# A change to a kernel

A Trainium2 kernel in raw Bass. Each change is traced through the code before it is run; then its result is given, and at the end why.

## The inputs

The reference program's inputs, by name, type and shape:

~~~text
x: float32 [4, 512, 512]
ctx_2048: float32 [4, 512, 512]
mask_1x1xSxS2_fc1: float32 [1, 1, 512, 512]
mask_Bx1xSxS2_ff1: float32 [4, 1, 512, 512]
mask_BxS2_bf1: bool [4, 512]
L0_xattn_ln1_s: float32 [512]
L0_xattn_ln1_b: float32 [512]
L0_xattn_w_qkv: float32 [512, 1536]
L0_xattn_b_qkv: float32 [1536]
L0_xattn_w_ao: float32 [512, 512]
L0_xattn_b_ao: float32 [512]
L0_xattn_ln2_s: float32 [512]
L0_xattn_ln2_b: float32 [512]
L0_xattn_w_q: float32 [512, 512]
L0_xattn_b_q: float32 [512]
L0_xattn_w_kv: float32 [512, 1024]
L0_xattn_b_kv: float32 [1024]
L0_xattn_w_co: float32 [512, 512]
L0_xattn_b_co: float32 [512]
L0_xattn_ln3_s: float32 [512]
L0_xattn_ln3_b: float32 [512]
L0_xattn_w1: float32 [512, 2048]
L0_xattn_b1: float32 [2048]
L0_xattn_w2: float32 [2048, 512]
L0_xattn_b2: float32 [512]
L1_xattn_ln1_w: float32 [512]
L1_xattn_ln1_b: float32 [512]
L1_xattn_q_w: float32 [512, 512]
L1_xattn_q_b: float32 [512]
L1_xattn_k_w: float32 [512, 512]
L1_xattn_k_b: float32 [512]
L1_xattn_v_w: float32 [512, 512]
L1_xattn_v_b: float32 [512]
L1_xattn_cproj_w: float32 [512, 512]
L1_xattn_cproj_b: float32 [512]
L1_xattn_ln2_w: float32 [512]
L1_xattn_ln2_b: float32 [512]
L1_xattn_fc_w: float32 [512, 2048]
L1_xattn_fc_b: float32 [2048]
L1_xattn_proj_w: float32 [2048, 512]
L1_xattn_proj_b: float32 [512]
~~~

## The kernel

This version passes the check below. Parts that the changes do not touch are left out, as marked.

~~~python
import concourse.bass as bass
from concourse import mybir
from contextlib import ExitStack
P = 128
B, S, D = 4, 512, 512
HEADS, HD = 16, 32
HID = 4 * D
KT = D // P
TT = S // P
G = P // HD
NG = HEADS // G
EPS = 1e-5
SCALE = HD ** -0.5
MASKED = 1.7014118346046923e38
ITEMS = NG * TT * G
S_BANKS, T_BANKS, U_RING, PT_RING = 2, 2, 4, 5
LAG_T = 3
LAG_AV = LAG_T + 2
LAG_NORM = LAG_AV + KT + 1
STEPS = ITEMS + LAG_NORM + 1
UP = HID // 2 // P
SLOTS = 4
# ... lines 23 to 28 stand in the diff
V_AT = [ITEMS + at for at in (3, 5, 9, 10)]
# ... lines 30 to 36 stand in the diff
        return
    engine.wait_ge(sem, value)
def alone(engine, held):
    engine.sem_inc(held, 1)
class Phase:
    pass
class Counts:
# ... lines 44 to 47 left out
    def add(self, name, n):
        self.at[name] = self[name] + n
def xattn_program(nc, ins, out):
# ... lines 51 to 67 left out
        ph = Phase()
        ph.kind, ph.src, ph.dst, ph.weights = kind, src, dst, weights
        ph.ln, ph.bq, ph.bk, ph.bv, ph.out_bias = ln, bq, bk, bv, bo
        ph.attention, ph.cross = True, kind != "self"
        ph.tiles = 2 * TT if ph.cross else TT
        ph.pro_jobs = ph.tiles + 2 + TT
        ph.resid_src = src
        phases.append(ph)
    def mlp_phase(half, src, resid_src, dst, weights, ln, b1, b2):
        ph = Phase()
        ph.kind, ph.src, ph.resid_src, ph.dst, ph.weights = "mlp", src, resid_src, dst, weights
        ph.ln, ph.b1, ph.half, ph.out_bias = ln, b1, half, b2
        ph.attention, ph.cross = False, False
        ph.tiles = TT
        ph.pro_jobs = TT
# ... lines 83 to 105 left out
    for ph in phases:
        names = list(ph.ln) + ([ph.bq[0], ph.bk[0], ph.bv[0]] if ph.attention else [ph.b1])
        for name in names:
            if name not in vec_at:
                vec_at[name] = vec_cols
# ... lines 111 to 118 stand in the diff
        ph.nxt = phases[index + 1] if index + 1 < len(phases) else None
        ph.base = {k: counts[k] for k in names}
        ph.job0, ph.dfree0 = job, dfree
        nxt_jobs = ph.nxt.pro_jobs if ph.nxt else 0
        if ph.attention:
            ph.jobs = 2 * (NG - 1) + ph.pro_jobs + TT
            ph.dfrees = ph.jobs
            counts.add("item", B * ITEMS)
            counts.add("tentry", B * (ITEMS + NG))
            counts.add("group", B * NG)
            counts.add("qk", B * NG)
            counts.add("enc", B * TT * ph.cross)
            counts.add("mask", {"self": TT, "cross": B * TT, "keys": B}[ph.kind])
        else:
            ph.jobs = UP + TT + TT
            ph.dfrees = 2 * TT
            counts.add("afree", B * UP)
            counts.add("h", B * UP)
        job += B * ph.jobs - ph.pro_jobs + nxt_jobs
        dfree += B * ph.dfrees - ph.pro_jobs + nxt_jobs
# ... lines 139 to 146 stand in the diff
    ctx = ExitStack()
    with ctx:
        def sb(name, shape, dt=f32):
            return ctx.enter_context(nc.sbuf_tensor(name, shape, dt))
        def sem(name):
            return ctx.enter_context(nc.semaphore(name))
        w_hi = sb("w_hi", [P, SLOTS, KT, D], f32r)
        w_lo = sb("w_lo", [P, SLOTS, KT, D], f32r)
        xin = sb("xin", [P, 2, D])
# ... lines 156 to 159 left out
        q_stack = sb("q_stack", [P, 2, G, S], f32r)
        k_stack = sb("k_stack", [P, 2, G, S], f32r)
# ... lines 162 to 176 left out
        mask = sb("mask", [P, TT, S])
        maskadd = sb("maskadd", [P, TT, S])
        mask_u8 = mask[:, TT - 1, 0:P].bitcast(u8)
        res = sb("res", [P, 2, D])
        y32_of = {True: res[:, :, :].rearrange("p s (k q) -> p s k q", q=P),
                  False: mask[:, 0:2, :].rearrange("p s (k q) -> p s k q", q=P)}
        obias = sb("obias", [P, D])
# ... lines 184 to 213 left out
        job_done = sem("job_done")
        job_freed = sem("job_freed")
# ... lines 216 to 226 left out
        rspread_done = sem("rspread_done")
        ctx_done = sem("ctx_done")
        ctx_hi_done = sem("ctx_hi_done")
# ... lines 230 to 238 stand in the diff
            return t[bass.ds(b * S + tt * P, P), :]
        def vec(name, c):
            return vecs[:, vec_at[name] + c:vec_at[name] + c + 1]
        def t_entry(n):
            j = n // (TT * G)
            return n + sum(1 for jj in range(NG) if n > rb_item(jj))
        def rb_item(j):
            return min((j + 1) * TT * G - 1 + LAG_AV - LAG_T, ITEMS - 1)
        def rb_entry(j):
            return rb_item(j) + j + 1
        def rb_step(j):
            return (j + 1) * TT * G - 1 + LAG_AV
# ... lines 251 to 267 stand in the diff
            return ([("up", m) for m in range(UP)] + pro[0:2] + [("down", 0), ("down", 1)] + pro[2:4]
                    + [("down", 2), ("down", 3)] + pro[4:] + tail)
        def mlp_freed(ph, b, order, l):
# ... lines 271 to 273 left out
            if order[l][0] == "up":
                return True, b * UP + (ph.base["afree"] + l + 1)
            return False, d0 + (ph.dfree0 + sum(1 for kind, _ in order[:l + 1] if kind != "up"))
        def raw_of(ph, piece):
            shared = ph.index and phases[ph.index - 1].attention and piece < 3 * KT
            return (w_raw_qk if shared else w_raw)[:, piece % RAW, :]
        @block.sync
        def _(sp):
            def load_tile(to, tile, rep, before):
                ph, b = to
                if before is not None:
                    sp.wait_ge(job_done, rep + before)
                    alone(sp, sp_held)
                s = tile % 2
                src = ph.src if tile < TT else ctx_in
                sp.dma_start(xin[:, s, :], dram_rows(src, b, tile % TT)).then_inc(x_loaded[s], 16)
            def stack(ph, b, j, which, freed):
                st = (q_stack, k_stack)[which]
                sp.wait_ge(job_freed, freed)
                alone(sp, sp_held)
                places = ((0, qk_hi), (1, qk_lo), (2, qk_hi)) if which == 0 else ((0, qk_hi), (1, qk_hi), (2, qk_lo))
                for g in range(G):
                    for r, part in places:
# ... lines 297 to 315 stand in the diff
            def load_out_bias(ph):
                sp.dma_start(obias[:, :], ins[ph.out_bias].rearrange("(a n) -> a n", a=1).broadcast_to([P, D]))\
                    .then_inc(bias_loaded, 16)
            def load_mask(to, qt):
                sp.dma_start(mask[:, qt, :], dram_rows(mask_shared if to[0].kind == "self" else mask_batch, to[1], qt))\
# ... lines 321 to 341 stand in the diff
                        if n == LOAD_AT[tile]:
                            load_tile(to, tile, rep, None if tile < 2 else kp + tile - 1)
                    for qt in range(TT):
                        if to[0].kind == "cross" and n == group3 + G * qt + 5:
                            sp.wait_ge(scores_read, b * ITEMS + (ph.base["item"] + group3 + G * (qt + 1)))
                            alone(sp, sp_held)
                            load_mask(to, qt)
                    if to[0].kind == "keys" and n == group3 + 5:
                        sp.wait_ge(mask_done, b + (ph.base["mask"] + 1))
                        alone(sp, sp_held)
                        load_keys(to)
# ... lines 353 to 365 stand in the diff
                def freed(job):
                    return mlp_freed(ph, b, order, order.index(job))[1]
                def tile(t):
                    load_tile(to, t, rep, None if t < 2 else k + order.index(("tile", t - 2)) + 1)
                sp.wait_ge(job_done, rep + (k + 1))
                alone(sp, sp_held)
# ... lines 372 to 376 left out
                load_res(ph, b, 0)
                load_res(ph, b, 1)
# ... lines 379 to 381 left out
                store(ph, b, 0, freed(("down", 0)))
# ... lines 383 to 396 left out
            first = phases[0]
# ... lines 398 to 413 left out
        def _(pool):
# ... lines 415 to 419 left out
            def weight_low(ph, piece):
                slot, kt = divmod(piece, KT)
                pool.wait_ge(w_hi_done, ph.base["weight"] + piece + 1)
                nc.gpsimd.tensor_tensor(w_lo[:, slot, kt, :], raw_of(ph, piece), w_hi[:, slot, kt, :].bitcast(f32),
                                        ALU.subtract).then_inc(w_lo_done, 1)
            def ln_power(ph, b, t):
                n = b * TT + (ph.base["tile_ln"] + t + 1)
                pool.wait_ge(ln_mom, n)
                alone(pool, pool_held)
                nc.gpsimd.tensor_scalar(rstd[:, t % 2, 0:1], moments[:, t % 2, 1:2], EPS, None, ALU.add).then_inc(ln_eps, 1)
                pool.wait_ge(ln_eps, n)
                nc.gpsimd.tensor_tensor(rstd[:, t % 2, 1:2], rstd[:, t % 2, 0:1], minus_half[:, :], ALU.pow).then_inc(ln_rstd, 1)
            def y_low(ph, b, t, y32):
                pool.wait_ge(y_hi_done, b * TT + (ph.base["tile_ln"] + t + 1))
                nc.gpsimd.tensor_tensor(yT_lo[:, :, t * P:(t + 1) * P], y32[:, t % 2, :, :],
                                        yT_hi[:, :, t * P:(t + 1) * P].bitcast(f32), ALU.subtract).then_inc(y_lo_done, 1)
            def spread(ph, b, j):
                group = b * NG + (ph.base["group"] + j)
                pool.wait_ge(rinv_done, group + 1)
                ge(pool, ctx_lo_done, group)
                if ph.index == 0 and j == 0:
                    pool.wait_ge(vec_turned, 1)
                alone(pool, pool_held)
# ... lines 443 to 453 stand in the diff
                        if n == LN_AT[t] + 3:
                            y_low(*to, t, y32_of[True])
                    for j in range(NG):
                        if n == rb_step(j) - 1:
# ... lines 458 to 466 stand in the diff
                fresh = to and to[0] is not ph
                if to:
                    ln_power(*to, 0)
# ... lines 470 to 488 left out
            first = phases[0]
# ... lines 490 to 496 left out
            for ph in phases:
                if ph.out_bias:
                    pool.wait_ge(bias_loaded, 16 * (ph.base["bias"] + 1))
                bodies(pool, ph, attention_body if ph.attention else mlp_body)
        @block.tensor
        def _(pe):
# ... lines 503 to 507 left out
            def bank_free(ph, rep, k):
                ge(pe, job_freed, rep + (k - 1 + freed_dd(ph)))
            def transposes(k, slot):
# ... lines 511 to 513 left out
                ins_.then_inc(job_done, 1)
            def ln_job(ph, b, t, k):
                pe.wait_ge(ln_norm, b * TT + (ph.base["tile_ln"] + t + 1))
                transposes(k, t % 2)
            def enc_job(ph, b, t, k):
                s = t % 2
                pe.wait_ge(x_loaded[s], 16 * (b * (ph.tiles // 2) + (ph.base[f"x{s}"] + TT // 2 + t // 2 + 1)))
                transposes(k, s)
            def weights_ready(ph, slot):
                pe.wait_ge(w_lo_done, ph.base["weight"] + KT * (slot + 1))
            def y_ready(ph, b):
                pe.wait_ge(y_lo_done, b * TT + (ph.base["tile_ln"] + TT))
# ... lines 526 to 530 left out
            def v_job(ph, tt, k):
                hi, lo = (encT_hi, encT_lo) if ph.cross else (yT_hi, yT_lo)
                t = slice(tt * P, (tt + 1) * P)
                for kt in range(KT):
                    last = three(job_bank_of(k)[:, :], (hi[:, kt, t], lo[:, kt, t]),
                                 (w_hi[:, 2, kt, :], w_lo[:, 2, kt, :]), kt == 0, kt == KT - 1)
                last.then_inc(job_done, 1)
            def qk_job(ph, j, which, k, parts=range(KT)):
                for kt in parts:
                    last = qk_part(ph, j, which, k, kt)
                    if kt == KT - 1:
                        last.then_inc(job_done, 1)
# ... lines 543 to 547 left out
            def scores(ph, b, n):
                j, r = divmod(n, TT * G)
                qt, g = divmod(r, G)
                group = b * NG + (ph.base["qk"] + j)
                if r == 0:
                    for which in range(2):
                        pe.wait_ge(stacked[which], 16 * 3 * G * (group + 1))
                if n >= S_BANKS:
                    done = rowmin_done if ph.kind == "keys" else scores_read
                    pe.wait_ge(done, b * ITEMS + (ph.base["item"] + n - S_BANKS + 1))
                mm(score_bank[n % S_BANKS][:, :], q_stack[0:3 * HD, j % 2, g, qt * P:(qt + 1) * P],
                   k_stack[0:3 * HD, j % 2, g, :], start=True, stop=True).then_inc(scores_done, 1)
            def trans_bank_free(ph, b, e):
                if e >= T_BANKS:
                    pe.wait_ge(trans_read, b * (ITEMS + NG) + (ph.base["tentry"] + e - T_BANKS + 1))
            def transpose_item(ph, b, n):
                e = t_entry(n)
                pe.wait_ge(exp_done, b * ITEMS + (ph.base["item"] + n + 1))
                trans_bank_free(ph, b, e)
                for kt in range(KT):
                    last = nc.tensor.transpose(trans_bank[e % T_BANKS][:, kt * P:(kt + 1) * P],
                                               probs[:, n % U_RING, kt * P:(kt + 1) * P], ident[:, :])
                last.then_inc(trans_done, 1)
            def values(ph, b, step, rep, k):
                for kt in range(KT):
# ... lines 573 to 577 left out
                    if kt == 0:
                        if m == 0:
                            pe.wait_ge(job_freed, rep + (k + freed_dd(ph)))
                        if r == 0 and j >= 2:
                            pe.wait_ge(ctx_done, b * NG + (ph.base["group"] + j - 1))
                        pe.wait_ge(trans_read, b * (ITEMS + NG) + (ph.base["tentry"] + t_entry(m) + 1))
                    product = mm(av_bank[j % 2][HD * g:HD * (g + 1), qt * P:(qt + 1) * P],
                                 v_sb[:, kt, j * P + HD * g:j * P + HD * (g + 1)], pT[:, m % PT_RING, kt, :],
                                 start=kt == 0, stop=kt == KT - 1)
                    if kt == KT - 1:
                        product.then_inc(av_done, 1)
            def reciprocals(ph, b, j):
                e = rb_entry(j)
                pe.wait_ge(rspread_done, b * NG + (ph.base["group"] + j + 1))
                trans_bank_free(ph, b, e)
                for qt in range(TT):
# ... lines 594 to 610 stand in the diff
                    if n < ITEMS:
                        scores(ph, b, n)
                    if 0 <= n - LAG_T < ITEMS:
                        transpose_item(ph, b, n - LAG_T)
                    values(ph, b, n, rep, k)
# ... lines 616 to 627 stand in the diff
                                        y_ready(*to)
                                    else:
                                        pe.wait_ge(job_freed, rep + (kp + to[0].tiles + dd))
                                    if to[0] is not ph:
                                        weights_ready(to[0], which)
                                bank_free(ph, rep, kq)
                            if jj < NG:
                                qk_job(ph, jj, which, kq, parts)
                            else:
                                qk_job(to[0], 0, which, kq, parts)
                    for tile in range(to[0].tiles):
                        if n == TILE_AT[tile]:
                            bank_free(ph, rep, kp + tile)
                            prologue_tile(*to, tile, kp + tile)
                    for tt in range(TT):
                        if to[0].attention and n == V_AT[tt]:
                            if to[0] is not ph:
                                weights_ready(to[0], 2)
# ... lines 646 to 656 stand in the diff
                y_ready(ph, b)
                for l, (kind, n) in enumerate(order):
                    by_act, freed = mlp_freed(ph, b, order, l - 2)
                    pe.wait_ge(job_freed_act if by_act else job_freed, freed)
                    if kind == "up":
                        if n % KT == 0:
                            weights_ready(ph, n // KT)
                        c = slice((n % KT) * P, (n % KT + 1) * P)
                        for kt in range(KT):
                            end = three(job_bank_of(k + l)[:, :], (w_hi[:, n // KT, kt, c], w_lo[:, n // KT, kt, c]),
                                        (yT_hi[:, kt, :], yT_lo[:, kt, :]), kt == 0, kt == KT - 1)
                        end.then_inc(job_done, 1)
                    elif kind == "tile":
                        prologue_tile(*to, n, k + l)
                    elif kind == "down":
# ... lines 672 to 679 left out
                        end.then_inc(job_done, 1)
# ... lines 681 to 683 left out
                    else:
                        if n == 0:
                            y_ready(*to)
                        if n == 1:
                            pe.wait_ge(job_freed, mlp_freed(ph, b, order, order.index(("tile", to[0].tiles - 1)))[1])
# ... lines 689 to 693 left out
            first = phases[0]
# ... lines 695 to 708 left out
        def _(dve):
            def ln_moments(ph, b, t):
                s = t % 2
                n = b * TT + (ph.base["tile_ln"] + t + 1)
                dve.wait_ge(x_loaded[s], 16 * (b * (ph.tiles // 2) + (ph.base[f"x{s}"] + t // 2 + 1)))
                nc.vector.bn_stats(stats[:, s, :], xin[:, s, :]).then_inc(ln_stats, 1)
# ... lines 715 to 717 left out
            def ln_normalise(ph, b, t):
                s = t % 2
                dve.wait_ge(ln_rstd, b * TT + (ph.base["tile_ln"] + t + 1))
                nc.vector.tensor_scalar(xin[:, s, :], xin[:, s, :], moments[:, s, 0:1], rstd[:, s, 1:2],
                                        ALU.subtract, ALU.mult).then_inc(ln_norm, 1)
            def ln_scale(ph, b, t, done, bank_, y32):
                dve.wait_ge(job_done, done)
                if t >= 2:
                    dve.wait_ge(y_lo_done, b * TT + (ph.base["tile_ln"] + t - 1))
# ... lines 727 to 729 left out
                op.then_inc(job_freed, 1)
            def enc_low(ph, b, t, k):
                dve.wait_ge(enc_hi_done, b * TT + (ph.base["enc"] + t + 1))
                ts = slice(t * P, (t + 1) * P)
                nc.vector.tensor_tensor(encT_lo[:, :, ts], job_bank_of(k)[:, :].rearrange("p (k q) -> p k q", q=P),
                                        encT_hi[:, :, ts].bitcast(f32), ALU.subtract).then_inc(job_freed, 1)
            def qk_low(ph, b, j, which, k):
                name, c = (ph.bq, ph.bk)[which]
                dve.wait_ge(qk_hi_done, 2 * (b * NG + (ph.base["qk"] + j)) + (which + 1))
                nc.vector.scalar_tensor_tensor(out=qk_lo[:, which, :], in0=job_bank_of(k)[:, :], scalar=vec(name, c + j),
                                               in1=qk_hi[:, which, :].bitcast(f32), op0=ALU.add, op1=ALU.subtract)\
                    .then_inc(job_freed, 1)
            def v_copy(tt, rep, k, reader=None):
                dve.wait_ge(job_done, rep + (k + 1))
                if reader:
                    dve.wait_ge(av_done, reader[1] * ITEMS + (reader[0].base["item"] + ITEMS))
                nc.vector.tensor_copy(v_sb[:, tt, :], job_bank_of(k)[:, :]).then_inc(job_freed, 1)
            def front(ph, b, n):
                item = b * ITEMS + ph.base["item"]
                m_done = ph.base["mask"]
                qt = n // G % TT
                if ph.kind == "keys":
                    if n >= ITEMS:
                        return
                    dve.wait_ge(scores_done, item + (n + 1))
                    if n >= U_RING:
                        dve.wait_ge(trans_done, b * (ITEMS + NG) + (ph.base["tentry"] + t_entry(n - U_RING) + 1))
                    if n == 0:
                        dve.wait_ge(w_lo_done, ph.base["weight"] + PIECES)
# ... lines 759 to 764 left out
                if n < ITEMS:
                    dve.wait_ge(scores_done, item + (n + 1))
                    if n >= U_RING:
                        dve.wait_ge(trans_done, b * (ITEMS + NG) + (ph.base["tentry"] + t_entry(n - U_RING) + 1))
                    if n == 0:
                        dve.wait_ge(w_lo_done, ph.base["weight"] + PIECES)
                        dve.wait_ge(mask_done, m_done + TT if ph.kind == "self" else b * TT + (m_done + TT))
                    if n >= 1:
                        dve.wait_ge(scores_read, item + n)
# ... lines 774 to 776 left out
                if 1 <= n <= ITEMS:
                    m = n - 1
                    if n == ITEMS:
                        dve.wait_ge(scores_read, item + ITEMS)
                        alone(dve, dve_held)
                    nc.vector.tensor_tensor_reduce(out=probs[:, m % U_RING, :], in0=probs[:, m % U_RING, :],
                                                   in1=maskadd[:, m // G % TT, :], scale=1.0, scalar=3.0e38,
                                                   op0=ALU.add, op1=ALU.min, accum_out=rowmin[:, m:m + 1])\
                        .then_inc(rowmin_done, 1)
            def invert(ph, b, j):
                dve.wait_ge(exp_done, b * ITEMS + (ph.base["item"] + (j + 1) * TT * G))
                if j >= 1:
                    dve.wait_ge(rspread_done, b * NG + (ph.base["group"] + j))
                nc.vector.reciprocal(rinv[:, :], rowsum[:, j * TT * G:(j + 1) * TT * G]).then_inc(rinv_done, 1)
            def normalise(ph, b, j):
                dve.wait_ge(trans_read, b * (ITEMS + NG) + (ph.base["tentry"] + rb_entry(j) + 1))
                dve.wait_ge(av_done, b * ITEMS + (ph.base["item"] + TT * G * (j + 1)))
                nc.vector.tensor_tensor(ctx32[:, :], av_bank[j % 2][:, :], ctx32[:, :], ALU.mult).then_inc(ctx_done, 1)
            def ctx_low(ph, b, j):
                name, c = ph.bv
                dve.wait_ge(ctx_hi_done, b * NG + (ph.base["group"] + j + 1))
                nc.vector.scalar_tensor_tensor(out=ctxT_lo[:, j, :], in0=ctx32[:, :], scalar=vec(name, c + j),
# ... lines 799 to 811 stand in the diff
                    .then_inc(mask_done, 1)
            def keys_part(to):
                dve.wait_ge(mask_loaded[TT - 1], 16 * (to[1] + (to[0].base["mask"] // TT + 1)))
                nc.vector.tensor_scalar(maskadd[:, 0, :], mask_u8, 1.0, MASKED, ALU.subtract, ALU.mult)\
                    .then_inc(mask_done, 1)
            def hidden_low(ph, b, m):
# ... lines 818 to 834 stand in the diff
                        if n == rb_step(jj) - 2:
                            invert(ph, b, jj)
                        if n == norm_step(jj):
                            normalise(ph, b, jj)
                        if n == norm_step(jj) + 1:
                            ctx_low(ph, b, jj)
                    for t in range(TT):
                        if n == LN_AT[t]:
                            ln_moments(*to, t)
                        if n == LN_AT[t] + 1:
                            ln_normalise(*to, t)
                        if n == LN_AT[t] + 3:
                            ln_scale(*to, t, rep + (kp + t + 1), job_bank_of(kp + t), y32_of[True])
                        if to[0].cross and n == TILE_AT[TT + t] + 1:
                            enc_low(*to, t, kp + TT + t)
                        if to[0].kind == "cross" and n == group3 + G * t + 9:
                            dve.wait_ge(rowmin_done, b * ITEMS + (ph.base["item"] + group3 + G * (t + 1)))
                            mask_part(to, t)
                    if to[0].kind == "keys" and n == ITEMS:
                        dve.wait_ge(rowmin_done, b * ITEMS + (ph.base["item"] + ITEMS))
                        keys_part(to)
# ... lines 856 to 864 stand in the diff
                def place(job):
                    return k + order.index(job)
                def down(tt):
                    kk = place(("down", tt))
                    add_residual(ph, b, tt, rep + (kk + 1), kk)
# ... lines 870 to 899 left out
            first = phases[0]
# ... lines 901 to 913 left out
        def _(act):
            def y_high(ph, b, t, freed, y32):
                act.wait_ge(job_freed, freed)
                nc.scalar.activation(yT_hi[:, :, t * P:(t + 1) * P], y32[:, t % 2, :, :], ACT.Copy).then_inc(y_hi_done, 1)
            def enc_high(ph, b, t, rep, k):
                act.wait_ge(job_done, rep + (k + 1))
# ... lines 920 to 922 left out
            def qk_high(ph, b, j, which, rep, k):
                name, c = (ph.bq, ph.bk)[which]
                act.wait_ge(job_done, rep + (k + 1))
                ge(act, stacked[which], 16 * 3 * G * (b * NG + (ph.base["qk"] + j)))
                nc.scalar.activation(qk_hi[:, which, :], job_bank_of(k)[:, :], ACT.Identity, bias=vec(name, c + j))\
                    .then_inc(qk_hi_done, 1)
            def exponent(ph, b, n):
                act.wait_ge(rowmin_done, b * ITEMS + (ph.base["item"] + n + 1))
                nc.scalar.activation(probs[:, n % U_RING, :], probs[:, n % U_RING, :], ACT.Exp, bias=rowmin[:, n:n + 1],
                                     scale=-1.0, accum_out=rowsum[:, n:n + 1]).then_inc(exp_done, 1)
            def copy_item(ph, b, n):
                e = t_entry(n)
                act.wait_ge(trans_done, b * (ITEMS + NG) + (ph.base["tentry"] + e + 1))
                if n >= PT_RING:
                    act.wait_ge(av_done, b * ITEMS + (ph.base["item"] + n - PT_RING + 1))
                nc.scalar.activation(pT[:, n % PT_RING, :, :].rearrange("p k q -> p (k q)"), trans_bank[e % T_BANKS][:, :],
                                     ACT.Copy).then_inc(trans_read, 1)
            def copy_reciprocals(ph, b, j):
                e = rb_entry(j)
                act.wait_ge(trans_done, b * (ITEMS + NG) + (ph.base["tentry"] + e + 1))
                if j >= 1:
                    act.wait_ge(ctx_lo_done, b * NG + (ph.base["group"] + j))
                nc.scalar.activation(ctx32[:, :], trans_bank[e % T_BANKS][:, :], ACT.Copy).then_inc(trans_read, 1)
            def ctx_high(ph, b, j):
                name, c = ph.bv
                act.wait_ge(ctx_done, b * NG + (ph.base["group"] + j + 1))
                nc.scalar.activation(ctxT_hi[:, j, :], ctx32[:, :], ACT.Identity, bias=vec(name, c + j))\
                    .then_inc(ctx_hi_done, 1)
            def weight_fetch(ph, piece):
                slot, kt = divmod(piece, KT)
                if piece >= RAW:
                    act.wait_ge(w_lo_done, ph.base["weight"] + piece - RAW + 1)
                act.dma_start(raw_of(ph, piece), ph.weights[slot](kt)).then_inc(w_loaded[piece % RAW], 16)
            def weight_high(ph, piece, upto):
                slot, kt = divmod(piece, KT)
                if piece + RAW - 1 < upto:
                    weight_fetch(ph, piece + RAW - 1)
                act.wait_ge(w_loaded[piece % RAW], 16 * ((ph.base["weight"] + piece) // RAW + 1))
                nc.scalar.activation(w_hi[:, slot, kt, :], raw_of(ph, piece), ACT.Copy).then_inc(w_hi_done, 1)
            def weight_run(ph, first, upto):
                for piece in range(first, min(first + RAW - 1, upto)):
# ... lines 964 to 972 stand in the diff
                for n in range(STEPS):
                    j, i = divmod(n, TT * G)
                    m = n - LAG_T - 1
                    if 0 <= m < ITEMS:
                        copy_item(ph, b, m)
                    if 1 <= n <= ITEMS:
                        exponent(ph, b, n - 1)
                    for jj in range(NG):
                        if n == rb_step(jj) + 1:
                            copy_reciprocals(ph, b, jj)
                        if n == norm_step(jj):
                            ctx_high(ph, b, jj)
                    if fresh and n == PREFETCH:
                        act.wait_ge(job_done, rep + kp)
                        for which in range(2):
                            act.wait_ge(stacked[which], 16 * 3 * G * (ph.base["qk"] + B * NG))
                        for piece in range(RAW - 1):
                            weight_fetch(to[0], piece)
                    if fresh and 0 <= n - PREFETCH < 3 * KT:
                        weight_high(to[0], n - PREFETCH, 3 * KT)
# ... lines 993 to 999 stand in the diff
                            qk_high(*to, 0, which, rep, kp + to[0].tiles + which)
                    for t in range(TT):
                        if n == LN_AT[t] + 3:
                            y_high(*to, t, rep + (kp + t + 1 + dd), y32_of[True])
# ... lines 1004 to 1010 stand in the diff
                order = mlp_order(to)
                fresh = to and to[0] is not ph
                def hidden_high(m):
                    act.wait_ge(job_freed_act, b * UP + (ph.base["afree"] + m + 1))
                    nc.scalar.activation(hT_hi[:, m, :], h32[:, m % 3, :, :].rearrange("p k q -> p (k q)"), ACT.Copy)\
                        .then_inc(h_hi_done, 1)
                for m in range(UP):
                    act.wait_ge(job_done, rep + (k + m + 1))
                    if m >= 3:
                        act.wait_ge(h_lo_done, b * UP + (ph.base["h"] + m - 2))
                    nc.scalar.activation(h32[:, m % 3, :, :].rearrange("p k q -> p (k q)"), job_bank_of(k + m)[:, :],
                                         ACT.Gelu_apprx_tanh, bias=vec(ph.b1, ph.half * UP + m)).then_inc(job_freed_act, 1)
# ... lines 1023 to 1031 left out
                if fresh:
# ... lines 1033 to 1035 left out
                    act.wait_ge(job_done, rep + (k + order.index(("down", 3)) + 1))
# ... lines 1037 to 1041 left out
            first = phases[0]
# ... lines 1043 to 1073 left out
~~~

## The check

Each version is built for the chip and then run in the instruction-level simulator with its race detector on. The run must end, and the outputs must be finite and agree with the reference within bounds. A version can fail by a data race, a semaphore race, a deadlock, NaN or inf, wrong values, a read of memory that it has not written, or a refusal by the build. The simulator fills memory that was never written with NaN and refuses most reads of bytes that still belong to an earlier tile.

## Change 1, to the kernel above

~~~diff
--- before.py
+++ after.py
@@ -23,6 +23,7 @@
 RAW = 4
 PIECES = SLOTS * KT
 PREFETCH = (NG - 1) * TT * G - 4
+OUT_AT = [5 + part * 11 // 16 for part in range(TT * KT)]
 LN_AT = [36 + 3 * t for t in range(TT)]
 TILE_AT = [at + 2 for at in LN_AT] + [49, 51, 54, 56]
 LOAD_AT = [LN_AT[0] - 2] * 2 + [TILE_AT[t - 2] + 1 for t in range(2, 2 * TT)]
@@ -30,7 +31,7 @@
 def qk_at(j, which):
     if j == 1:
         return [2 * which + part // 2 for part in range(KT)]
-    first = TT * G * (j - 1) - 6 if j < NG else ITEMS - 7
+    first = {2: 16, 3: 26, NG: ITEMS - 7}[j]
     return [first + KT * which + part for part in range(KT)]
 def ge(engine, sem, value):
     if isinstance(value, int) and value <= 0:
@@ -111,8 +112,8 @@
                 vec_names.append(name)
                 vec_cols += ins[name].shape[0] // P
     counts = Counts()
-    names = ("afree", "x0", "x1", "tile_ln", "item", "tentry", "group", "qk", "enc", "res0", "res1",
-             "store0", "store1", "bias", "mask", "weight", "h")
+    names = ("afree", "x0", "x1", "tile_ln", "item", "tentry", "group", "qk", "enc", "res0", "res1", "res2", "res3",
+             "store0", "store1", "store2", "store3", "bias", "mask", "weight", "h")
     job, dfree = phases[0].pro_jobs, phases[0].pro_jobs
     for index, ph in enumerate(phases):
         ph.index = index
@@ -139,8 +140,10 @@
         counts.add("tile_ln", B * TT)
         for s in range(2):
             counts.add(f"x{s}", B * ph.tiles // 2)
-            counts.add(f"res{s}", B * TT // 2)
-            counts.add(f"store{s}", B * TT // 2)
+        ph.res_slots = TT if ph.attention else 2
+        for s in range(ph.res_slots):
+            counts.add(f"res{s}", B * TT // ph.res_slots)
+            counts.add(f"store{s}", B * TT // ph.res_slots)
         if ph.out_bias:
             counts.add("bias", 1)
         counts.add("weight", PIECES)
@@ -230,9 +233,9 @@
         ctx_lo_done = sem("ctx_lo_done")
         h_hi_done = sem("h_hi_done")
         h_lo_done = sem("h_lo_done")
-        res_loaded = [sem(f"res_loaded{i}") for i in range(2)]
+        res_loaded = [sem(f"res_loaded{i}") for i in range(TT)]
         res_biased = sem("res_biased")
-        stored = [sem(f"stored{i}") for i in range(2)]
+        stored = [sem(f"stored{i}") for i in range(TT)]
         dve_held, pool_held, sp_held = sem("dve_held"), sem("pool_held"), sem("sp_held")
         block = ctx.enter_context(nc.Block())
         def dram_rows(t, b, tt):
@@ -251,17 +254,33 @@
         def norm_step(j):
             return (j + 1) * TT * G - 1 + LAG_NORM
         def bodies(engine, ph, body):
-            with engine.Fori(0, B - 1) as b:
-                body(ph, b, (ph, b + 1))
-            body(ph, B - 1, (ph.nxt, 0) if ph.nxt else None)
+            last = (ph.nxt, 0) if ph.nxt else None
+            if ph.attention:
+                body(ph, 0, (ph, 1), False)
+                with engine.Fori(1, B - 1) as b:
+                    body(ph, b, (ph, b + 1), True)
+                body(ph, B - 1, last, True)
+            else:
+                with engine.Fori(0, B - 1) as b:
+                    body(ph, b, (ph, b + 1))
+                body(ph, B - 1, last)
         def job_bank_of(k):
             return job_bank[k % 2]
-        def start(ph, b):
-            return b * ph.jobs, ph.job0
+        def start(ph, b, prev=False):
+            return b * ph.jobs, ph.job0 - TT * prev
+        def qk_place(k, prev, j, which):
+            return k + 2 * (j - 1) + which + TT * (prev and j > 1)
+        def pro_place(k, prev):
+            return k + 2 * (NG - 1) + TT * prev
+        def res_tile(ph, tt):
+            return res[:, tt, :] if tt < 2 else xin[:, tt - 2, :] if ph.attention else res[:, tt - 2, :]
+        def res_count(ph, b, tt, what, done):
+            slots = ph.res_slots
+            return 16 * (b * (TT // slots) + (ph.base[f"{what}{tt % slots}"] + tt // slots + done))
         def freed_dd(ph):
             return ph.dfree0 - ph.job0
-        def out_place(k, to):
-            return k + 2 * (NG - 1) + (to[0].pro_jobs if to else 0)
+        def out_place(k, to, prev):
+            return pro_place(k, prev) + (to[0].pro_jobs if to else 0)
         def mlp_order(to):
             pro = [("tile", t) for t in range(to[0].tiles)] if to else []
             tail = [("qk", w) for w in range(2)] + [("v", t) for t in range(TT)] if to and to[0].attention else []
@@ -297,19 +316,21 @@
                         sp.dma_start(st[HD * r:HD * (r + 1), j % 2, g, :].bitcast(f32),
                                      part[HD * g:HD * (g + 1), which, :].bitcast(f32)).then_inc(stacked[which], 16)
             def load_res(ph, b, tt):
-                s = tt % 2
-                if tt >= 2:
-                    sp.wait_ge(stored[s], 16 * (b * (TT // 2) + (ph.base[f"store{s}"] + tt // 2)))
+                s = tt % ph.res_slots
+                if tt >= ph.res_slots:
+                    sp.wait_ge(stored[s], res_count(ph, b, tt, "store", 0))
                     alone(sp, sp_held)
-                sp.dma_start(res[:, s, :], dram_rows(ph.resid_src, b, tt)).then_inc(res_loaded[s], 16)
+                sp.dma_start(res_tile(ph, tt), dram_rows(ph.resid_src, b, tt)).then_inc(res_loaded[s], 16)
             def store(ph, b, tt, freed):
                 sp.wait_ge(job_freed, freed)
                 alone(sp, sp_held)
-                sp.dma_start(dram_rows(ph.dst, b, tt), res[:, tt % 2, :]).then_inc(stored[tt % 2], 16)
+                sp.dma_start(dram_rows(ph.dst, b, tt), res_tile(ph, tt)).then_inc(stored[tt % ph.res_slots], 16)
+            def all_stored(ph, b):
+                for s in range(ph.res_slots):
+                    sp.wait_ge(stored[s], res_count(ph, b, TT - ph.res_slots + s, "store", 1))
+                    alone(sp, sp_held)
             def body_end(ph, b, to):
-                for s in range(2):
-                    sp.wait_ge(stored[s], 16 * (b * (TT // 2) + (ph.base[f"store{s}"] + TT // 2)))
-                    alone(sp, sp_held)
+                all_stored(ph, b)
                 if to and to[0] is not ph and to[0].out_bias:
                     sp.wait_ge(res_biased, to[0].base["bias"] * B * TT)
                     load_out_bias(to[0])
@@ -321,21 +342,25 @@
                     .then_inc(mask_loaded[qt], 16)
             def load_keys(to):
                 sp.dma_start(mask_u8, mask_keys[bass.ds(to[1], 1), :].broadcast_to([P, S])).then_inc(mask_loaded[TT - 1], 16)
-            def attention_body(ph, b, to):
-                rep, k = start(ph, b)
+            def attention_body(ph, b, to, prev):
+                rep, k = start(ph, b, prev)
                 dd = freed_dd(ph)
-                kp = k + 2 * (NG - 1)
-                ko = out_place(k, to)
+                kp = pro_place(k, prev)
+                ko = out_place(k, to, prev)
                 group3 = ITEMS - TT * G
                 for n in range(STEPS):
-                    j, i = divmod(n, TT * G)
+                    for tt in range(TT):
+                        if prev and n == OUT_AT[KT * tt + KT - 1] + 3:
+                            store(ph, b - 1, tt, rep + (k + 2 + tt + 1 + dd))
+                    if prev and n == LOAD_AT[0]:
+                        all_stored(ph, b - 1)
                     for which in range(2):
                         for jj in range(1, NG):
                             if n == qk_at(jj, which)[-1] + 2:
                                 if jj >= 2:
                                     sp.wait_ge(scores_done, b * ITEMS + (ph.base["item"] + TT * G * (jj - 1)))
                                     alone(sp, sp_held)
-                                stack(ph, b, jj, which, rep + (k + 2 * (jj - 1) + which + 1 + dd))
+                                stack(ph, b, jj, which, rep + (qk_place(k, prev, jj, which) + 1 + dd))
                         if to[0].attention and n == qk_at(NG, which)[-1] + 2:
                             stack(*to, 0, which, rep + (kp + to[0].tiles + which + 1 + dd))
                     for tile in range(to[0].tiles):
@@ -353,13 +378,14 @@
                     if n == group3 + 12:
                         sp.wait_ge(y_lo_done, to[1] * TT + (to[0].base["tile_ln"] + TT))
                         alone(sp, sp_held)
-                        load_res(ph, b, 0)
-                        load_res(ph, b, 1)
-                for tt in range(TT):
-                    store(ph, b, tt, rep + (ko + tt + 1 + dd))
-                    if tt + 2 < TT:
-                        load_res(ph, b, tt + 2)
-                body_end(ph, b, to)
+                        sp.wait_ge(job_done, rep + (kp + to[0].tiles))
+                        alone(sp, sp_held)
+                        for tt in range(TT):
+                            load_res(ph, b, tt)
+                if to[0] is not ph:
+                    for tt in range(TT):
+                        store(ph, b, tt, rep + (ko + tt + 1 + dd))
+                    body_end(ph, b, to)
             def mlp_body(ph, b, to):
                 rep, k = start(ph, b)
                 order = mlp_order(to)
@@ -443,11 +469,12 @@
                 nc.gpsimd.tensor_copy(rspread[:, :].rearrange("p (n d) -> p n d", d=HD),
                                       rinv[:, :].unsqueeze(2).broadcast_to([P, TT * G, HD])).then_inc(rspread_done, 1)
             def bias_res(ph, b, tt):
-                s = tt % 2
-                pool.wait_ge(res_loaded[s], 16 * (b * (TT // 2) + (ph.base[f"res{s}"] + tt // 2 + 1)))
-                nc.gpsimd.tensor_tensor(res[:, s, :], res[:, s, :], obias[:, :], ALU.add).then_inc(res_biased, 1)
-            def attention_body(ph, b, to):
+                pool.wait_ge(res_loaded[tt % ph.res_slots], res_count(ph, b, tt, "res", 1))
+                nc.gpsimd.tensor_tensor(res_tile(ph, tt), res_tile(ph, tt), obias[:, :], ALU.add).then_inc(res_biased, 1)
+            def attention_body(ph, b, to, prev):
                 for n in range(STEPS):
+                    if prev and n < TT:
+                        bias_res(ph, b - 1, n)
                     for t in range(TT):
                         if n == LN_AT[t]:
                             ln_power(*to, t)
@@ -458,9 +485,9 @@
                             spread(ph, b, j)
                     if to[0] is not ph and 0 <= n - PREFETCH < 3 * KT:
                         weight_low(to[0], n - PREFETCH)
-                for tt in range(TT):
-                    bias_res(ph, b, tt)
                 if to[0] is not ph:
+                    for tt in range(TT):
+                        bias_res(ph, b, tt)
                     for piece in range(3 * KT, PIECES):
                         weight_low(to[0], piece)
             def mlp_body(ph, b, to):
@@ -594,17 +621,22 @@
                     last = nc.tensor.transpose(trans_bank[e % T_BANKS][:, qt * P:(qt + 1) * P],
                                                rspread[:, qt * P:(qt + 1) * P], ident[:, :])
                 last.then_inc(trans_done, 1)
-            def out_job(ph, b, tt, rep, k):
-                bank_free(ph, rep, k)
+            def out_job(ph, b, tt, rep, k, parts=range(KT)):
+                if 0 in parts:
+                    bank_free(ph, rep, k)
+                    if tt == 0:
+                        weights_ready(ph, 3)
+                        pe.wait_ge(ctx_lo_done, b * NG + (ph.base["group"] + NG))
                 t = slice(tt * P, (tt + 1) * P)
-                for kt in range(KT):
+                for kt in parts:
                     last = three(job_bank_of(k)[:, :], (ctxT_hi[:, kt, t], ctxT_lo[:, kt, t]),
                                  (w_hi[:, 3, kt, :], w_lo[:, 3, kt, :]), kt == 0, kt == KT - 1)
-                last.then_inc(job_done, 1)
-            def attention_body(ph, b, to):
-                rep, k = start(ph, b)
+                    if kt == KT - 1:
+                        last.then_inc(job_done, 1)
+            def attention_body(ph, b, to, prev):
+                rep, k = start(ph, b, prev)
                 dd = freed_dd(ph)
-                kp = k + 2 * (NG - 1)
+                kp = pro_place(k, prev)
                 group3 = ITEMS - TT * G
                 for n in range(STEPS):
                     j, i = divmod(n, TT * G)
@@ -616,12 +648,16 @@
                     for jj in range(NG):
                         if n == rb_step(jj):
                             reciprocals(ph, b, jj)
+                    for tt in range(TT):
+                        parts = [kt for kt in range(KT) if n == OUT_AT[KT * tt + kt]]
+                        if prev and parts:
+                            out_job(ph, b - 1, tt, rep, k + 2 + tt, parts)
                     for jj in range(1, NG + 1):
                         for which in range(2):
                             parts = [part for part in range(KT) if n == qk_at(jj, which)[part]]
                             if not parts or (jj == NG and not to[0].attention):
                                 continue
-                            kq = k + 2 * (jj - 1) + which if jj < NG else kp + to[0].tiles + which
+                            kq = qk_place(k, prev, jj, which) if jj < NG else kp + to[0].tiles + which
                             if 0 in parts:
                                 if jj == NG:
                                     if which == 0:
@@ -646,11 +682,9 @@
                             kv = kp + to[0].tiles + 2 + tt
                             bank_free(ph, rep, kv)
                             v_job(to[0], tt, kv)
-                ko = out_place(k, to)
-                weights_ready(ph, 3)
-                pe.wait_ge(ctx_lo_done, b * NG + (ph.base["group"] + NG))
-                for tt in range(TT):
-                    out_job(ph, b, tt, rep, ko + tt)
+                if to[0] is not ph:
+                    for tt in range(TT):
+                        out_job(ph, b, tt, rep, out_place(k, to, prev) + tt)
             def mlp_body(ph, b, to):
                 rep, k = start(ph, b)
                 order = mlp_order(to)
@@ -799,13 +833,12 @@
                                                in1=ctxT_hi[:, j, :].bitcast(f32), op0=ALU.add, op1=ALU.subtract)\
                     .then_inc(ctx_lo_done, 1)
             def add_residual(ph, b, tt, done, k):
-                s = tt % 2
                 dve.wait_ge(job_done, done)
                 if ph.out_bias:
                     dve.wait_ge(res_biased, b * TT + (ph.base["bias"] * B * TT + tt + 1))
                 else:
-                    dve.wait_ge(res_loaded[s], 16 * (b * (TT // 2) + (ph.base[f"res{s}"] + tt // 2 + 1)))
-                nc.vector.tensor_tensor(res[:, s, :], job_bank_of(k)[:, :], res[:, s, :], ALU.add).then_inc(job_freed, 1)
+                    dve.wait_ge(res_loaded[tt % ph.res_slots], res_count(ph, b, tt, "res", 1))
+                nc.vector.tensor_tensor(res_tile(ph, tt), job_bank_of(k)[:, :], res_tile(ph, tt), ALU.add).then_inc(job_freed, 1)
             def mask_part(to, qt):
                 dve.wait_ge(mask_loaded[qt], 16 * (to[1] + (to[0].base["mask"] // TT + 1)))
                 nc.vector.tensor_scalar(maskadd[:, qt, :], mask[:, qt, :], 1.0, -10000.0, ALU.subtract, ALU.mult)\
@@ -818,17 +851,20 @@
                 dve.wait_ge(h_hi_done, b * UP + (ph.base["h"] + m + 1))
                 nc.vector.tensor_tensor(hT_lo[:, m, :], h32[:, m % 3, :, :].rearrange("p k q -> p (k q)"),
                                         hT_hi[:, m, :].bitcast(f32), ALU.subtract).then_inc(h_lo_done, 1)
-            def attention_body(ph, b, to):
-                rep, k = start(ph, b)
-                kp = k + 2 * (NG - 1)
+            def attention_body(ph, b, to, prev):
+                rep, k = start(ph, b, prev)
+                kp = pro_place(k, prev)
                 group3 = ITEMS - TT * G
                 for n in range(STEPS):
                     j, i = divmod(n, TT * G)
                     front(ph, b, n)
+                    for tt in range(TT):
+                        if prev and n == OUT_AT[KT * tt + KT - 1] + 2:
+                            add_residual(ph, b - 1, tt, rep + (k + 2 + tt + 1), k + 2 + tt)
                     for which in range(2):
                         for jj in range(1, NG):
                             if n == qk_at(jj, which)[-1] + 2:
-                                qk_low(ph, b, jj, which, k + 2 * (jj - 1) + which)
+                                qk_low(ph, b, jj, which, qk_place(k, prev, jj, which))
                         if to[0].attention and n == qk_at(NG, which)[-1] + 2:
                             qk_low(*to, 0, which, kp + to[0].tiles + which)
                     for jj in range(NG):
@@ -856,9 +892,10 @@
                     for tt in range(TT):
                         if to[0].attention and n == min(V_AT[tt] + 2, STEPS - 1):
                             v_copy(tt, rep, kp + to[0].tiles + 2 + tt, (ph, b))
-                ko = out_place(k, to)
-                for tt in range(TT):
-                    add_residual(ph, b, tt, rep + (ko + tt + 1), ko + tt)
+                if to[0] is not ph:
+                    ko = out_place(k, to, prev)
+                    for tt in range(TT):
+                        add_residual(ph, b, tt, rep + (ko + tt + 1), ko + tt)
             def mlp_body(ph, b, to):
                 rep, k = start(ph, b)
                 order = mlp_order(to)
@@ -964,9 +1001,9 @@
                     weight_fetch(ph, piece)
                 for piece in range(first, upto):
                     weight_high(ph, piece, upto)
-            def attention_body(ph, b, to):
-                rep, k = start(ph, b)
-                kp = k + 2 * (NG - 1)
+            def attention_body(ph, b, to, prev):
+                rep, k = start(ph, b, prev)
+                kp = pro_place(k, prev)
                 dd = freed_dd(ph)
                 group3 = ITEMS - TT * G
                 fresh = to[0] is not ph
@@ -993,7 +1030,7 @@
                     for which in range(2):
                         for jj in range(1, NG):
                             if n == qk_at(jj, which)[-1] + 1:
-                                qk_high(ph, b, jj, which, rep, k + 2 * (jj - 1) + which)
+                                qk_high(ph, b, jj, which, rep, qk_place(k, prev, jj, which))
                         if to[0].attention and n == qk_at(NG, which)[-1] + 1:
                             if fresh:
                                 act.wait_ge(w_lo_done, to[0].base["weight"] + 3 * KT)
@@ -1004,7 +1041,7 @@
                         if to[0].cross and n == TILE_AT[TT + t]:
                             enc_high(*to, t, rep, kp + TT + t)
                 if fresh:
-                    act.wait_ge(job_done, rep + (out_place(k, to) + TT))
+                    act.wait_ge(job_done, rep + (out_place(k, to, prev) + TT))
                     weight_run(to[0], 3 * KT, PIECES)
             def mlp_body(ph, b, to):
                 rep, k = start(ph, b)
~~~

### Trace

1. Hunks in order.
   - `OUT_AT` is new; `qk_at` for j=2 moves from step 10 to step 16.
   - Counters `res0..3` and `store0..3` depend on `ph.res_slots` (4 for attention, 2 for mlp).
   - `res_loaded` and `stored` grow to four semaphores each.
   - `bodies` peels body 0 of an attention phase. `start`, `qk_place`, `pro_place` and `out_place` renumber the jobs. `res_tile` puts residual tiles 2 and 3 in `xin`.
   - SP: load, store and the store waits move. Pool: `bias_res` goes to steps 0..3 of the next body.
   - PE: `out_job` is split over steps 5..15 of the next body. DVE: `add_residual` moves likewise. ACT: only job numbers change.

2. Constants: ITEMS=64, LAG_NORM=10, STEPS=75. `OUT_AT` is 5,5,6,7 | 7,8,9,9 | 10,11,11,12 | 13,13,14,15. qk for j=1 runs in steps 0..3, j=2 in 16..23, j=3 in 26..33, and NG in 57..64. PE therefore emits qk1 (k, k+1), out (k+2..k+5), qk2 (k+6, k+7), qk3 (k+8, k+9), then kp=k+10. `qk_place` and `pro_place` give these same numbers.

3. Does the count join between bodies? `ph.jobs` = 6 + pro_jobs + 4. Body 0 runs from job0 over 6+pro jobs, ending at job0+jobs-4. Body 1 starts at `b * ph.jobs, ph.job0 - TT`, the same number. The last body adds 10 + next pro_jobs + 4 and ends at job0 + 4·jobs - pro + next, as the counter says. Jobs per body are 20 (10 prologue) or 24 (14), both even, so `k % 2` still names the right bank.

4. `job_freed` is one count, so DVE must free in job order. DVE steps: qk1 at 3 and 5; residuals at 9, 11, 14, 17; qk2 at 21, 25; qk3 at 31, 35; LN from 39. The order matches. PE tile 0 (step 5) needs job k freed at DVE 3. Tile 2 (10) needs DVE 9, tile 3 (13) needs DVE 11, qk2 (16, 20) needs DVE 14 and 17. Each is an earlier step, so no cycle comes from the banks.

5. Does an open accumulation lose its bank? Tile 0 spans steps 5..7 in k's bank and tile 1 starts at step 7 in the other one. Within step 7 the loop over `tt` finishes tile 0 first. Only one group is ever open per job bank.

6. Residual storage. In body b at step 60 SP waits `y_lo_done` for all four tiles, then `job_done, rep + (kp + to[0].tiles)`, then loads four tiles. `res` doubles as `y32_of[True]`; its last readers are `y_high` and `y_low`, ended by `y_lo_done`. `xin` was last read by transposes (step 47, or 56 for cross), ended by the `job_done` wait. No xin load follows step 52, so the tiles stay intact.

7. End of their life: stores at steps 10, 12, 15, 18 of the next body wait for the matching `job_freed`. At step 34 `all_stored(ph, b - 1)` precedes `load_tile` of tiles 0 and 1. `ln_scale` writes `res` at DVE step 39; it depends on `job_done` of that tile, hence on `x_loaded`, issued after the store waits. Both buffers are covered.

8. Values for four slots: for b=1, `res_count(ph, 0, tt, "store", 1)` = 16(base+1); for b=3's own store, 16(3+base+1)=16(base+4), and `B*TT//4`=4 is added to the base. For mlp, tt=2 with done 0 gives 16(2b+base+1) and `all_stored` gives 16(2b+base+2), the earlier figures. Each slot has at most one DMA in flight before its wait, so partial counts of two DMAs cannot mix; the Trainium skill's DMA page warns of exactly such sharing.

9. Waits that leave the body end. PE used to wait `ctx_lo_done` before the next body; now that wait sits in `out_job` at step 5, after `values(5)` in the same step. Could `values` overwrite `av_bank[0]` while the old `normalise` reads it? At m=0 it first waits `job_freed, rep + (k + freed_dd(ph))`. With k lowered by four, that is exactly the last v_copy, at DVE step 74, behind `normalise(2)` at 57 and `normalise(3)` at 73 on the DVE's FIFO queue. It also proves `v_sb` written.

10. Other first uses without an in-body wait.
   - Score banks 0 and 1: PE waits both `stacked` for group 0; which=1 needs `qk_low` at DVE 66, after the fronts for items 62 and 63.
   - Trans banks 0 and 1: entries 66 and 67 were read by ACT by step 69; `transpose_item` waits `exp_done` of the new item, later on ACT's FIFO queue.
   - `probs` slots: DVE waits `scores_done` of the new items, which PE completes after the old transposes.
   - `pT` slots: ACT waits the new `trans_done`, after all old values matmuls on PE.

11. Is `ctxT` overwritten while the late out jobs read it? New `ctx_high(0)` runs at step 25, after `ctx_done` from `normalise` at DVE 25. DVE had waited `job_done` of tile 3 at step 17, so the reads ended. `ctx_low` follows on DVE itself.

12. `q_stack` slot 1 for j=1 is restacked after `job_freed` of job k, whose matmuls follow all old scores on PE. For j=2 and j=3 the `scores_done` waits remain; they arrive at SP 21..35, before items 32 and 48 use them.

13. `ctx32`, `rspread` and `rinv` at j=0: `spread` still waits `ctx_lo_done, group`, and the reciprocal copy depends on that spread. DVE itself passed old `normalise(3)`, which depends on the old spread, before new `invert`.

14. Weights: slot 3 must outlive out jobs. The fresh load of pieces 12..15 waits `out_place(k, to, prev) + TT`, the last out job; the prefetch into slots 0..2 waits `rep + kp`, after qk3. `weights_ready(ph, 3)` is satisfied from before DVE step 0.

15. Phase change: the last body runs b-1's out early, its own at the end, and `body_end` waits all four slots before later loads. DRAM rows of batch 0 read at step 34 for the next phase were stored and waited long before. Pool does b-1's bias at steps 0..3, then its own after the loop, so `res_biased` rises in residual order.

16. Legality: `res_tile` gives [128, 512] fp32 SBUF slices to Pool, DVE and DMA; Pool touches no PSUM. Four added semaphores and no new tensors; the semaphore total lies in lines left out. The `bodies` calls of the other engines and the values index lines are left out too.

17. Forecast: nothing found breaks. The riskiest new access is residual data held in `xin` across bodies, closed by the `job_done` wait before `load_res` and `all_stored` before `load_tile`; next is `av_bank` reuse, closed by the `job_freed` wait at m=0. The version should pass.

Verdict before the run: it passes the check (chance of passing: 83 in 100).

### Result

The version passed the check.

## Why change 1 passed

A near version deadlocked:

~~~text
DeadlockException: Deadlock detected!
simulate(): machine quiescent with 6 timeline(s) still parked — deadlock:
  Core 0: ACT waits for PE, PE waits for ACT.
  The program has branches, so an instruction said to be still to come may never run.
  Core 0: ACT is stuck at I-28490 (FusedRegOps, just before kernel.py:964): job_done (Sem126) is 28 and must be >= 31. PE I-4981 (Matmult, kernel.py:534) adds 1 on each pass of its loop, and PE is stuck in that loop at I-28388; 305 more instructions would add to it.
[cut]
~~~

From that version to this one:

~~~diff
--- before.py
+++ after.py
@@ -1003,6 +1003,6 @@
                     weight_high(ph, piece, upto)
             def attention_body(ph, b, to, prev):
-                rep, k = start(ph, b)
-                kp = k + 2 * (NG - 1)
+                rep, k = start(ph, b, prev)
+                kp = pro_place(k, prev)
                 dd = freed_dd(ph)
                 group3 = ITEMS - TT * G
@@ -1031,5 +1031,5 @@
                         for jj in range(1, NG):
                             if n == qk_at(jj, which)[-1] + 1:
-                                qk_high(ph, b, jj, which, rep, k + 2 * (jj - 1) + which)
+                                qk_high(ph, b, jj, which, rep, qk_place(k, prev, jj, which))
                         if to[0].attention and n == qk_at(NG, which)[-1] + 1:
                             if fresh:
~~~

The easiest place to break was the renumbering of jobs. With `prev`, each engine must count four jobs lower for the j=1 projections, because the previous batch's out jobs now follow them. ACT does this in `rep, k = start(ph, b, prev)`, used through `qk_place(k, prev, jj, which)`.

The near version kept `start(ph, b)` and `k + 2 * (jj - 1) + which` on ACT. Its `kp` and its j=2 and j=3 numbers come out the same; the j=1 number is four too high, and so, later, would be the last body's wait on `out_place(k, to, prev) + TT`, which the run never reached. With a first phase of 10 prologue jobs (the phase list is left out), body 1 has rep 20 and the true offset 10 - 4 = 6. The j=1 wait should be 27; the near version waits for 31, the third out job. That is the message's "28 and must be >= 31": 28 means both j=1 projections are done.

ACT parks at step 2 with two exponents issued. PE then most likely parks at step 5, where `transpose_item` needs the third `exp_done`; the message says only that PE waits for ACT. The out jobs come later in that step, and `bank_free` would also need `qk_low`, which waits for `qk_hi_done`. The rule comes from the code: a wait may not count a job that needs the waiter's later work.

The trace in hindsight. The forecast was right. Steps 2 to 4 carry the decision: the order k, k+1, out k+2..k+5, then k+6 onward, the join between bodies, and the DVE frees at 3, 5, 9, 11, 14, 17 all recount. The gap is on ACT: step 1 says "ACT: only job numbers change", and no later step puts numbers into the `job_done` wait of `qk_high`, the very wait that hung the near version; step 2 gives the right places but stops there. Step 16 names its left-out lines. The pass settles the bank, `xin` and `av_bank` orders for the simulator; on a chip they are not run.

To carry over. When jobs counted by one semaphore are reordered, put numbers into every engine's wait for the first body with the new order, and check that no wait counts a job which itself needs that engine's later work.
